# A change to a kernel

A Trainium2 kernel in Tile. Each change is traced through the code before it is run; then its result is given, and at the end why.

## The inputs

From the reference program:

~~~python
kernel_name = 'mk_xattn_ffn_d1_seqx_r4_f78b94'
~~~

The reference program's inputs, by name, type and shape:

~~~text
x: float32 [4, 512, 256]
ctx_1024: float32 [4, 1024, 256]
mask_BxS2_ik0: int32 [4, 1024]
L0_xattn_w_q: float32 [256, 256]
L0_xattn_w_k: float32 [256, 256]
L0_xattn_w_v: float32 [256, 256]
L0_xattn_w_o: float32 [256, 256]
L0_ffn_ln1_weight: float32 [256]
L0_ffn_ln1_bias: float32 [256]
L0_ffn_ln2_weight: float32 [256]
L0_ffn_ln2_bias: float32 [256]
L0_ffn_qkv_weight: float32 [384, 256]
L0_ffn_proj_weight: float32 [256, 256]
L0_ffn_router_weight: float32 [8, 256]
L0_ffn_moe_w1: float32 [8, 256, 512]
L0_ffn_moe_w2: float32 [8, 512, 256]
~~~

## The kernel

This version passes the check below. Parts that the changes do not touch are left out, as marked.

~~~python
from contextlib import ExitStack
import concourse.bass as bass
import concourse.tile as tile
from concourse import mybir
from concourse._compat import with_exitstack
F32 = mybir.dt.float32
I32 = mybir.dt.int32
AF = mybir.ActivationFunctionType
ALU = mybir.AluOpType
AX = mybir.AxisListType
PSUM = bass.MemoryType.PSUM
ENGINE = mybir.EngineType
P = 128
B, S, SK, D = 4, 512, 1024, 256
H, DK, KVH, REP = 16, 16, 4, 4
E, F = 8, 512
NQT = S // P
NKC = SK // P
NC = H // 4
KC = D // P
M = B * NC
EPS = 1e-5
SCALE = 0.25
# ... lines 24 to 33 stand in the diff
C_FOLD = C_ROPE + SK
C_ID = C_FOLD + P
# ... lines 36 to 42 left out
class Plan:
    def __init__(self):
        self.pieces = []
    def add(self, cost, first, last, f, *args, behind=None, lag=1, also=None):
        waits = [(n, l) for n, l in ((behind, lag), (also, 1)) if n is not None]
        self.pieces.append([cost, first, last, f, args, waits, None])
        return len(self.pieces) - 1
    def chain(self, first, last, pieces, behind=None):
        slack = last - first - sum(lag for _, lag, _, _ in pieces)
        at = first
        for n, (cost, lag, f, args) in enumerate(pieces):
            at += lag
            behind = self.add(
                cost, at, at + max(slack * (n + 1) // len(pieces), 0), f, *args, behind=behind, lag=lag
            )
        return behind
    def spread(self, start, end):
        steps = {T: [] for T in range(start, end)}
        left = sorted(range(len(self.pieces)), key=lambda n: (self.pieces[n][2], n))
        for T in range(start, end):
# ... lines 63 to 67 left out
            for n in list(left):
                cost, first, last, f, args, waits, _ = self.pieces[n]
                done = [(self.pieces[k][6], lag) for k, lag in waits]
# ... lines 71 to 76 left out
        assert not left, [self.pieces[n] for n in left]
# ... lines 78 to 100 left out
):
    nc = tc.nc
    keep = ctx.enter_context(tc.tile_pool(name="keep", bufs=1))
    k2 = ctx.enter_context(tc.tile_pool(name="k2", bufs=2))
    k3 = ctx.enter_context(tc.tile_pool(name="k3", bufs=3))
    psw = ctx.enter_context(tc.tile_pool(name="psw", bufs=4, space=PSUM))
    pss = ctx.enter_context(tc.tile_pool(name="pss", bufs=3, space=PSUM))
    pso = ctx.enter_context(tc.tile_pool(name="pso", bufs=1, space=PSUM))
    def bank(name):
        return psw.tile([P, 512], F32, tag="w", name=name)
    ident = keep.tile([P, P], F32, name="ident")
    rank = keep.tile([P, E], F32, name="rank")
    xt = keep.tile([P, B, NQT, D], F32, name="xt")
    wo_sb = keep.tile([P, KC, D], F32, name="wo_sb")
    qkv_sb = keep.tile([P, KC, 384], F32, name="qkv_sb")
    proj_sb = keep.tile([P, KC, D], F32, name="proj_sb")
# ... lines 117 to 122 stand in the diff
        nc.gpsimd.tensor_tensor(r, v, power.to_broadcast([P, n]), ALU.pow)
        return r
# ... lines 125 to 129 left out
    def statistics(src, n, tag, name):
        st = k2.tile([P, n, 6], F32, tag=f"st{tag}", name=f"st{name}")
        mv = k2.tile([P, n, 2], F32, tag=f"mv{tag}", name=f"mv{name}")
# ... lines 133 to 136 left out
    def transposed(dst, src, name, weight=None):
        ps = bank(name)
# ... lines 139 to 159 left out
        for _, count in pattern:
# ... lines 161 to 166 left out
    table = tc.dram_tile([E * TOKENS, ROW], F32, name="table")
    filled, scattered, padded = [], [], []
# ... lines 169 to 176 left out
        before = named["before"] = keep.tile([P, P], F32, name="before")
# ... lines 178 to 200 left out
    def after(inst, others):
        for o in others:
            tc.add_manual_dep(
                inst.ins,
                o.ins.name,
                mybir.DependencyInfo(mybir.DependencyClass.Sync, mybir.DependencyReason.DATA),
                reason="rows of a table",
            )
    keys, values, norms = {}, {}, {}
    HALF = 2 * H
    def norms_of(b):
        mv = statistics(lambda i: xt[:, b, i, :], NQT, "n", f"n{b}")
# ... lines 213 to 218 left out
        norms[b] = mv, flat, power_of(flat, 2 * NQT, "n", f"n{b}")
    def norms_end(b):
        mv, flat, r = norms[b]
        newton(flat, r, 2 * NQT, "n", f"n{b}")
        both = k2.tile([P, NQT], F32, tag="both", name=f"both{b}")
# ... lines 224 to 250 stand in the diff
        yield
        if h == 0:
            keys[b] = keep.tile([P, NQT, KVH * DK], F32, tag=f"keys{b}", name=f"keys{b}")
            values[b] = keep.tile([P, NQT, KVH * DK], F32, tag=f"values{b}", name=f"values{b}")
        q = k2.tile([P, 2, D], F32, tag="q", name=f"q{n}", bufs=1)
        for i in range(2):
            ps = bank(f"psq{n}_{i}")
            for c in range(KC):
                nc.tensor.matmul(
                    ps[:, :384],
                    hT[:, c, i * P : (i + 1) * P],
                    qkv_sb[:, c, :],
                    start=(c == 0),
# ... lines 264 to 271 stand in the diff
                kv[j][:, t0 : t0 + 2, :]
                .rearrange("p t (k d) -> p (t k) d", d=DK)
# ... lines 274 to 276 left out
        def grouped(x):
            return x.rearrange("p (k r) d -> p k r d", r=REP)
        if b == 0:
            yield
            yield
            yield
            at = k2.tile([P, HALF, DK], F32, tag="at", name=f"at{n}", bufs=1)
            nc.gpsimd.tensor_copy(grouped(at), of_batch(values, 0))
# ... lines 285 to 291 stand in the diff
                    grouped(pr[:, j]),
                    grouped(q.rearrange("p i (h d) -> p (i h) d", d=DK)),
                    of_batch(keys, j),
# ... lines 295 to 300 stand in the diff
            over = [P, b + 1, HALF]
# ... lines 302 to 307 stand in the diff
            nc.vector.reciprocal(top, top)
            nc.vector.tensor_tensor(sc, sc, top.unsqueeze(1).to_broadcast(over), ALU.mult)
            yield
            at = k2.tile([P, HALF, DK], F32, tag="at", name=f"at{n}", bufs=1)
# ... lines 312 to 318 stand in the diff
                    .unsqueeze(3)
# ... lines 320 to 328 stand in the diff
        yield
        h2 = k2.tile([P, 2, D], F32, tag="h2", name=f"h2{n}", bufs=1)
# ... lines 331 to 356 left out
        rows = k2.tile([P, 2, ROW], F32, tag="rows", name=f"rows{n}")
        for i in range(2):
            nc.vector.tensor_scalar(
# ... lines 360 to 365 stand in the diff
        ps = bank(f"psl{n}")
        for i in range(2):
            for c in range(KC):
# ... lines 369 to 376 left out
        lg = k2.tile(small, F32, tag="lg", name=f"lg{n}")
        m = k2.tile([P, 2, 1], F32, tag="m", name=f"m{n}")
# ... lines 379 to 384 stand in the diff
        nc.vector.reciprocal(m, m)
        nc.vector.tensor_tensor(lg, lg, m.to_broadcast(small), ALU.mult)
        cand = k2.tile(small, F32, tag="cand", name=f"cand{n}")
# ... lines 388 to 390 left out
        def largest(dst, src):
            nc.vector.tensor_reduce(m, src, AX.X, ALU.max)
            nc.vector.tensor_tensor(cand, src, m.to_broadcast(small), ALU.is_equal)
            nc.vector.tensor_tensor(cand, cand, ranks, ALU.mult)
# ... lines 395 to 400 stand in the diff
        nc.vector.tensor_tensor(chosen, picks[:, 0], picks[:, 1], ALU.add)
        nc.vector.tensor_tensor(rows[:, :, D : D + E], lg, chosen, ALU.mult)
# ... lines 403 to 408 stand in the diff
        nc.tensor.matmul(ps[:, E : 2 * E], before, chosen[:, 1, :], start=True, stop=False)
# ... lines 410 to 427 left out
        index = k2.tile([P, 2, 2], I32, tag="index", name=f"index{n}")
# ... lines 429 to 450 left out
        inst = nc.gpsimd.indirect_dma_start(
            out=table,
            out_offset=bass.IndirectOffsetOnAxis(ap=index, axis=0),
            in_=rows,
            in_offset=None,
            bounds_check=E * TOKENS - 1,
            oob_is_err=False,
        )
        tc.declare_no_dep(inst.ins, group=name, reason="each writes rows of its own")
# ... lines 460 to 463 left out
        spot = k2.tile(small, F32, tag="spot", name="spot", bufs=1)
        big = k2.tile(small, F32, tag="big", name="big", bufs=1)
        first = k2.tile(small, F32, tag="first", name="first", bufs=1)
# ... lines 467 to 473 left out
        index = k2.tile(small, I32, tag="pads", name="pads", bufs=1)
# ... lines 475 to 493 left out
    planned = {}
    def plan_list(pool, T, name, last):
        base, base0, count = named["base"], named["base0"], named["count"]
        n = pool.tile([P, E], F32, tag=f"ln{name}", name=f"ln{name}")
# ... lines 498 to 504 stand in the diff
            n.unsqueeze(2).to_broadcast(over),
# ... lines 506 to 512 left out
        end = pool.tile([P, 1], F32, tag=f"lend{name}", name=f"lend{name}")
# ... lines 514 to 525 left out
        hot = pool.tile([P, T, E], F32, tag=f"hot{T}", name=f"hot{name}")
# ... lines 527 to 546 left out
        at = pool.tile([P, 2, T], I32, tag=f"list{T}", name=f"list{name}")
        nc.vector.tensor_copy(at, sums)
        if last:
            valid = pool.tile([P, T], F32, tag="valid", name=f"valid{name}")
            nc.vector.tensor_scalar(valid, count[:, 0:T], end, None, ALU.is_le)
# ... lines 552 to 557 stand in the diff
    def divide(m):
        b, g = divmod(m, NC)
        if g == 0:
            on[b] = keep.tile([P, NQT, D], F32, tag="on", name=f"on{b}")
        ps = bank(f"psd{m}")
# ... lines 563 to 578 left out
    def project_o(b, t):
        h, i = divmod(t, 2)
        ps = bank(f"psp{b}_{t}")
# ... lines 582 to 589 left out
        nc.vector.tensor_tensor(xt[:, b, t, :], ps[:, 0:D], xt[:, b, t, :], ALU.add)
    halves = {(b, h): half(b, h) for b in range(B) for h in range(2)}
# ... lines 592 to 608 stand in the diff
            )
        nc.scalar.dma_start(out=ident, in_=consts[:, C_ID : C_ID + P])
        nc.scalar.dma_start(out=mask_sb, in_=mask.rearrange("b (k p) -> (b k) p", p=P))
# ... lines 612 to 626 left out
        for i, v in enumerate((ln1_w, ln1_b, ln2_w, ln2_b)):
# ... lines 628 to 640 stand in the diff
        kept = a1.tile([P, B * NKC], F32, name="kept")
# ... lines 642 to 648 stand in the diff
                ps[:, kc * 2 * DK : (kc + 1) * 2 * DK],
# ... lines 650 to 659 stand in the diff
            for i in range(2):
                engine.tensor_tensor(
                    r[:, :, i::2],
                    src[:, :, 1 - i :: 2],
                    over(f[:, DK + i : 2 * DK : 2]),
                    ALU.mult,
                )
# ... lines 667 to 673 stand in the diff
                kept[:, b * NKC : (b + 1) * NKC].unsqueeze(2).to_broadcast([P, NKC, 2 * DK]),
                ALU.mult,
# ... lines 676 to 679 left out
        def project_k(b, kc):
# ... lines 681 to 683 left out
            for c in range(KC):
                nc.tensor.matmul(
                    ps[:, 0:D],
                    context(b, kc, c),
                    wk_sb[:, c, :],
# ... lines 689 to 706 stand in the diff
                    spot[:, 4 * g : 4 * g + 4, :].rearrange("p j d -> p (j d)"),
# ... lines 708 to 714 stand in the diff
            for c in range(KC):
                nc.tensor.matmul(
                    ps[:, 0:D],
                    context(b, kc, c),
                    wv_sb[:, c, :],
                    start=(c == 0),
# ... lines 721 to 727 stand in the diff
            mv = statistics(lambda i: xt[:, b, i, :], NQT, "x", f"x{b}")
            v = k2.tile([P, NQT], F32, tag="vx", name=f"vx{b}")
            minus = k2.tile([P, NQT], F32, tag="minus", name=f"minus{b}")
# ... lines 731 to 733 left out
        def statistics_x_end(b):
            minus, v, r = xstat[b]
            newton(v, r, NQT, "x", f"x{b}")
# ... lines 737 to 743 stand in the diff
                engine.tensor_scalar(
                    xn[b, h][:, i, :],
                    xt[:, b, t, :],
                    minus[:, t : t + 1],
                    r[:, t : t + 1],
                    ALU.add,
# ... lines 750 to 761 stand in the diff
                    ps[:, 0:D],
                    xnT[b, h][:, c, i * P : (i + 1) * P],
                    wq_sb[:, c, :],
# ... lines 765 to 784 stand in the diff
                nc.vector.tensor_copy(q, ps)
            else:
                nc.scalar.copy(q, ps)
            (q2 if with_maximum else q1)[m] = q
        def maximum(m, c, j):
            b, g = divmod(m, NC)
            t, h = divmod(c, 2)
            if m not in mx:
                mx[m] = a2.tile([P, NQT, 4, 2], F32, tag="mx", name=f"mx{m}")
            rows = slice(32 * j, 32 * j + 32)
            ps = bank(f"psm{m}_{c}_{j}")
# ... lines 796 to 802 stand in the diff
            nc.vector.tensor_reduce(mx[m][:, t, j, h : h + 1], ps, AX.X, ALU.max)
# ... lines 804 to 818 stand in the diff
            )
            ex[m, kc, j] = a2.tile([P, S], F32, tag="ex", name=f"ex{m}_{kc}_{j}", bufs=8)
            nc.scalar.activation(ex[m, kc, j], ps, AF.Exp, scale=SCALE)
        def products(m, kc):
            b, g = divmod(m, NC)
            if kc == 0:
                av[m] = pso.tile([P, S], F32, tag="av", name=f"av{m}")
# ... lines 826 to 832 stand in the diff
                )
            if kc == NKC - 1:
                oraw[m] = k2.tile([P, S], F32, tag="oraw", name=f"oraw{m}", bufs=1)
                nc.scalar.copy(oraw[m], av[m])
# ... lines 837 to 842 left out
        plan = Plan()
        START, END = -AHEAD, 8 * M + 2
        divided = [plan.add(0.45, 8 * m + 9, 8 * m + 10, divide, m) for m in range(M)]
        for b in range(B):
            first = 32 * b - 32
            if b:
                turned = []
                for kc in range(NKC):
                    p = plan.add(
# ... lines 852 to 857 left out
                        also=turned[kc - KRING] if kc >= KRING else None,
                    )
                    turned.append(
                        plan.add(0.45, first, first + 6 + 11 * kc // 5, transpose_k, b, kc, behind=p, lag=2)
# ... lines 862 to 872 stand in the diff
                if kc == 3 and b + 1 < B:
                    plan.add(0, start, 32 * b + 2, load_ctx, b + 1, 1, behind=p, lag=0)
                if kc == 7 and b + 2 < B:
# ... lines 876 to 879 left out
            for h in range(2):
                q = plan.add(0.45, 32 * b + 34, 32 * b + 36 + h, transpose_o, b, h, behind=p)
                for t in (2 * h, 2 * h + 1):
# ... lines 883 to 894 stand in the diff
        for m in range(M):
            if m:
                plan.add(0.45, 8 * m - AHEAD - 7, 8 * m - AHEAD - 1, transpose_q, m, False)
# ... lines 898 to 900 left out
        for e in range(E):
            plan.add(0, 2 + 5 * e, 2 + 5 * e, fill, e)
# ... lines 903 to 912 stand in the diff
                project_k(0, kc)
# ... lines 914 to 918 left out
            if kc >= 2:
# ... lines 920 to 992 stand in the diff
            nc.tensor.matmul(
                ps,
                xT_of[k][:, c, :],
                w1_sb[:, bass.ds(where + c * F, F)],
# ... lines 997 to 1012 stand in the diff
                ps,
                hT_of[k][:, f * P : (f + 1) * P],
                w2_sb[:, bass.ds(weights_of[k] + f * D, D)],
# ... lines 1016 to 1063 stand in the diff
            yield
            for t in (2 * h, 2 * h + 1):
                project_o(B - 1, t)
            yield
        going = []
# ... lines 1069 to 1075 stand in the diff
                if next(g, StopIteration) is StopIteration:
                    going.remove(g)
# ... lines 1078 to 1092 stand in the diff
            n += 1
        else:
# ... lines 1095 to 1148 left out
def kernel(**inputs):
# ... lines 1150 to 1154 left out
    for name, a in _laid_out(inputs).items():
        a = np.ascontiguousarray(a)
        arrays[f"in_{name}_dram"] = a
        args.append(
            nc.dram_tensor(
# ... lines 1160 to 1162 left out
    args.append(nc.dram_tensor("out_0_dram", (B, S, D), F32, kind="ExternalOutput").ap())
# ... lines 1164 to 1167 left out
~~~

## The check

Each version is built for the chip and then run in the instruction-level simulator with its race detector on. The run must end, and the outputs must be finite and agree with the reference within bounds. A version can fail by a data race, a semaphore race, a deadlock, NaN or inf, wrong values, a read of memory that it has not written, or a refusal by the build. The simulator fills memory that was never written with NaN and refuses most reads of bytes that still belong to an earlier tile. Tile gives a tile its slot at its first write; tiles of one tag take their slots in the order in which the code first writes them, while other ready work may be reordered; a deadlock over slots is found when the kernel is built. The race detector takes semaphore waits and drains, with what follows from them, as order. Queue order serves between TensorE's matmuls and transposes, except in the row-tile case below; on another engine it does not order a compute instruction's write after an earlier compute instruction's read, whatever the distance. It also counts as data races, when nothing orders them, two engines on one PSUM bank and 32-partition quadrant, reads included; two matmuls from different row tiles of one tiling mode into one bank and quadrant; and two Pool instructions in which different Q7 cores both read or both write the same 16 partitions, the cores being counted from each operand's start partition. A wait on an engine's compute instruction covers its earlier compute instructions. Most reads of SBUF or PSUM bytes last written under another tensor's name are refused, padding included.

## Change 1, to the kernel above

~~~diff
--- before.py
+++ after.py
@@ -24,10 +24,12 @@
 MASKED = -40000.0
 AHEAD = 10
 VRING = 12
+KRING = 3
 ROW = D + E + 1
 TOKENS = B * S
 FAR = 1.0e6
 FIRST, SECOND = 9, 17
+SHARED = 2 * E * KC * F + FIRST * ROW + 2 * D + 2 * S + 3 * D
 LISTS = (FIRST, SECOND - FIRST, 39 - SECOND)
 ORDERED = {ENGINE.PE, ENGINE.Activation, ENGINE.DVE, ENGINE.Pool, ENGINE.SP}
 C_ROPE = 0
@@ -117,6 +119,35 @@
     router_sb = keep.tile([P, KC, E], F32, name="router_sb")
     ln_sb = keep.tile([P, 4, KC], F32, name="ln_sb")
     power = keep.tile([P, 1], F32, name="power")
+    shared = keep.tile([P, SHARED], F32, name="shared")
+    given = [0]
+    def part(n, size):
+        at = [given[0] + size * i for i in range(n)]
+        given[0] += n * size
+        return [shared[:, a : a + size] for a in at]
+    WEIGHTS = E * KC * F
+    SLOT = H * 2 * DK
+    [kT_even] = part(1, NC * SK)
+    ctx_ring = part(3, KC * 512)
+    w_ring = part(3, KC * D)
+    kaug_ring = part(KRING, SLOT)
+    [qaug_even] = part(1, NQT * SLOT)
+    vaug_last = part(VRING - NKC, SLOT)
+    [xn_all], [xnT_all] = part(1, 2 * D), part(1, 2 * D)
+    ra_ring, rb_ring = part(2, D), part(2, D)
+    assert given[0] == 2 * WEIGHTS
+    w1_sb, w2_sb = shared[:, 0:WEIGHTS], shared[:, WEIGHTS : 2 * WEIGHTS]
+    [rows_a] = part(1, FIRST * ROW)
+    qaug_odd = rows_a[:, 0 : NQT * SLOT]
+    ks_ring = xTe_ring = part(2, D)
+    q1_ring = h_ring = part(2, S)
+    y_ring = part(3, D)
+    kfac_ring, fac_all = y_ring[0:2], y_ring[2]
+    assert given[0] == SHARED
+    turns = {}
+    def turn(ring):
+        n = turns[id(ring)] = turns.get(id(ring), -1) + 1
+        return ring[n % len(ring)]
     nc.gpsimd.memset(power, -0.5)
     def power_of(v, n, tag, name):
         r = k2.tile([P, n], F32, tag=f"r{tag}", name=f"r{name}")
@@ -224,27 +255,43 @@
         back = k2.tile([P, NQT], F32, tag="back", name=f"back{b}")
         nc.vector.tensor_tensor(both, r[:, 0:NQT], r[:, NQT:], ALU.mult)
         nc.vector.tensor_tensor(back, flat[:, NQT:], r[:, NQT:], ALU.mult)
-        norms[b] = mv, both, back
+        minus = k2.tile([P, NQT], F32, tag="minus2", name=f"minus2{b}")
+        nc.vector.scalar_tensor_tensor(minus, mv[:, :, 0], -1.0, both, ALU.mult, ALU.mult)
+        norms[b] = mv, both, back, minus
     late = {}
     def products_of(name, b):
         if b < B - 1:
             return k2.tile([P, B - 1, HALF, DK], F32, tag="pr", name=name, bufs=1)
-        return late["pool"].tile([P, B, HALF, DK], F32, tag="prlast", name=name)
+        return late["pool"].tile([P, B, HALF, DK], F32, tag="prlast", name=name, bufs=2)
     def half(b, h):
         n = f"{b}_{h}"
+        last = b == B - 1
+        def pause(n=1):
+            return range(n if last else 0)
         if h == 0:
             norms_of(b)
         yield
+        for _ in pause(2):
+            yield
         if h == 0:
             norms_end(b)
-        mv, both, back = norms[b]
+        mv, both, back, minus = norms[b]
         t0 = 2 * h
         hn = k2.tile([P, 2, D], F32, tag="hn", name=f"hn{n}")
         for i in range(2):
             t = t0 + i
-            nc.vector.tensor_scalar(
-                hn[:, i, :], xt[:, b, t, :], mv[:, t, 0:1], both[:, t : t + 1], ALU.subtract, ALU.mult
-            )
+            if last:
+                nc.scalar.activation(
+                    hn[:, i, :],
+                    xt[:, b, t, :],
+                    AF.Identity,
+                    bias=minus[:, t : t + 1],
+                    scale=both[:, t : t + 1],
+                )
+            else:
+                nc.vector.tensor_scalar(
+                    hn[:, i, :], xt[:, b, t, :], mv[:, t, 0:1], both[:, t : t + 1], ALU.subtract, ALU.mult
+                )
         yield
         hT = wide(f"hT{n}")
         transposed(hT, lambda i: hn[:, i, :], f"psh{n}", 0)
@@ -264,8 +311,9 @@
                     stop=(c == KC - 1),
                 )
             nc.scalar.copy(q[:, i, :], ps[:, :D])
-            nc.vector.tensor_copy(keys[b][:, t0 + i, :], ps[:, D : D + KVH * DK])
-            nc.vector.tensor_copy(values[b][:, t0 + i, :], ps[:, D + KVH * DK : 384])
+            copy = nc.scalar.copy if last else nc.vector.tensor_copy
+            copy(keys[b][:, t0 + i, :], ps[:, D : D + KVH * DK])
+            copy(values[b][:, t0 + i, :], ps[:, D + KVH * DK : 384])
             yield
         def of_batch(kv, j):
             return (
@@ -285,7 +333,7 @@
             yield
         else:
             def engine(j):
-                return nc.vector if b == B - 1 and j % 2 else nc.gpsimd
+                return nc.vector if b >= 2 and j % 2 else nc.gpsimd
             pr = products_of(f"pr{n}", b)
             for j in range(b + 1):
                 engine(j).tensor_tensor(
@@ -295,6 +343,8 @@
                     ALU.mult,
                 )
             yield
+            for _ in pause():
+                yield
             sc = k2.tile([P, B, HALF], F32, tag="sc", name=f"sc{n}")[:, 0 : b + 1, :]
             top = k2.tile([P, HALF], F32, tag="top", name=f"top{n}")
             by_head = sc.rearrange("p j n -> p n j")
@@ -302,6 +352,8 @@
             nc.vector.tensor_reduce(sc, pr[:, 0 : b + 1], AX.X, ALU.add)
             nc.vector.tensor_reduce(top, by_head, AX.X, ALU.max)
             nc.vector.tensor_tensor(sc, sc, top.unsqueeze(1).to_broadcast(over), ALU.subtract)
+            for _ in pause(2):
+                yield
             nc.scalar.activation(sc, sc, AF.Exp, scale=SCALE)
             yield
             nc.vector.tensor_reduce(top, by_head, AX.X, ALU.add)
@@ -312,7 +364,7 @@
             pr = products_of(f"pv{n}", b)
             for j in range(b + 1):
                 engine(j).tensor_tensor(
-                    grouped(pr[:, j] if j else at),
+                    grouped(pr[:, j] if j or last else at),
                     of_batch(values, j),
                     sc[:, j, :]
                     .rearrange("p (k r) -> p k r", r=REP)
@@ -320,9 +372,20 @@
                     .to_broadcast([P, 2 * KVH, REP, DK]),
                     ALU.mult,
                 )
-            for j in range(1, b + 1):
-                (nc.vector if b == B - 1 else nc.gpsimd).tensor_tensor(at, at, pr[:, j], ALU.add)
-            yield
+            if last:
+                for _ in pause():
+                    yield
+                nc.vector.tensor_reduce(
+                    at.rearrange("p n d -> p (n d)"),
+                    pr.rearrange("p j n d -> p (n d) j"),
+                    AX.X,
+                    ALU.add,
+                )
+            for j in range(1, 1 if last else b + 1):
+                (nc.vector if b == 2 else nc.gpsimd).tensor_tensor(at, at, pr[:, j], ALU.add)
+            yield
+            for _ in pause(2):
+                yield
         aT = wide(f"aT{n}")
         rows_of = at.rearrange("p (i h) d -> p i (h d)", i=2)
         transposed(aT, lambda i: rows_of[:, i, :], f"psa{n}")
@@ -360,6 +423,8 @@
                 rows[:, i, 0:D], h2[:, i, :], mv2[:, i, 0:1], r[:, i : i + 1], ALU.subtract, ALU.mult
             )
         yield
+        for _ in pause():
+            yield
         xT = wide(f"xT{n}")
         transposed(xT, lambda i: rows[:, i, :], f"psx{n}", 2)
         yield
@@ -379,6 +444,8 @@
         lgs = ps[:, 0 : 2 * E].rearrange("p (i e) -> p i e", e=E)
         nc.vector.tensor_reduce(m, lgs, AX.X, ALU.max)
         nc.vector.tensor_tensor(lg, lgs, m.to_broadcast(small), ALU.subtract)
+        for _ in pause():
+            yield
         nc.scalar.activation(lg, lg, AF.Exp)
         yield
         nc.vector.tensor_reduce(m, lg, AX.X, ALU.add)
@@ -395,6 +462,8 @@
             nc.vector.tensor_reduce(m, cand, AX.X, ALU.max)
             nc.vector.tensor_tensor(dst, cand, m.to_broadcast(small), ALU.is_equal)
         largest(picks[:, 0], lg)
+        for _ in pause():
+            yield
         nc.vector.scalar_tensor_tensor(left, picks[:, 0], -2.0, lg, ALU.mult, ALU.add)
         largest(picks[:, 1], left)
         chosen = k2.tile(small, F32, tag="chosen", name=f"chosen{n}")
@@ -403,6 +472,8 @@
         token = named["token"]
         nc.gpsimd.tensor_copy(rows[:, :, D + E], token[:, NQT * b + t0 : NQT * b + t0 + 2])
         yield
+        for _ in pause():
+            yield
         base, before, ones = named["base"], named["before"], named["ones"]
         ps = bank(f"psr{n}")
         nc.tensor.matmul(ps[:, 0:E], before, chosen[:, 0, :], start=True, stop=True)
@@ -498,7 +569,7 @@
         nc.vector.tensor_tensor(n, base, base0, ALU.subtract)
         if last:
             nc.vector.tensor_scalar(n, n, float(P - 1), None, ALU.add)
-        ge = pool.tile([P, E, TOKENS // P], F32, tag=f"ge{name}", name=f"ge{name}")
+        ge = k2.tile([P, E, TOKENS // P], F32, tag="sc", name=f"ge{name}")
         over = [P, E, TOKENS // P]
         nc.vector.tensor_tensor(
             ge,
@@ -552,6 +623,41 @@
             nc.vector.tensor_tensor(hot, hot, valid.unsqueeze(2).to_broadcast(over), ALU.mult)
         planned[name] = hot, at
         yield
+    tiles, lists, gate, number = [], {}, {}, {}
+    def memory_of(name, what, shape, kind):
+        return (keep if name == "a" else late["pool"]).tile(
+            shape, kind, tag=f"{what}{name}", name=f"{what}{name}"
+        )
+    def load_list(name, T, memory):
+        hot, at = planned["c" if name == "d" else name]
+        at0 = FIRST if name == "d" else 0
+        hot = hot[:, at0 : at0 + T, :]
+        rows = memory.rearrange("p (t w) -> p t w", w=ROW)
+        first, end = {"a": (0, 16), "b": (16, 24), "c": (24, 32), "d": (0, 0)}[name]
+        for i in range(T):
+            n = at0 + i
+            row = nc.sync.value_load(at[0:1, 0, n : n + 1], min_val=0, max_val=E * TOKENS - P)
+            inst = nc.sync.dma_start(out=rows[:, i, :], in_=table[bass.ds(row, P), :])
+            if i == 0:
+                after(inst, scattered[first:end])
+            tiles.append((name, i, rows[:, i, :], at[0:1, 1, n : n + 1]))
+        gate[name] = memory_of(name, "gate", [P, T, 1], F32)
+        number[name] = memory_of(name, "number", [P, T, 1], I32)
+        lists[name] = rows, hot
+    def gates(name, i0, i1):
+        rows, hot = lists[name]
+        of = slice(i0, i1)
+        g8 = k2.tile([P, 9, E], F32, tag="g8", name=f"g8{name}{i0}", bufs=1)[:, 0 : i1 - i0, :]
+        nc.vector.tensor_tensor(g8, rows[:, of, D : D + E], hot[:, of, :], ALU.mult)
+        nc.vector.tensor_reduce(gate[name][:, of, 0], g8, AX.X, ALU.add)
+        nc.vector.tensor_copy(number[name][:, of, 0], rows[:, of, D + E])
+    def load_weights(e):
+        n = KC * F
+        for w_sb, source, width in ((w1_sb, moe_w1, F), (w2_sb, moe_w2, D)):
+            nc.sync.dma_start(
+                out=w_sb[:, e * n : (e + 1) * n].rearrange("p (c f) -> p c f", f=width),
+                in_=source[e].rearrange("(c p) f -> p c f", p=P),
+            )
     tc_order = tc.manual_schedule(engines=ORDERED)
     ctx.enter_context(tc_order)
     on, onT, oraw = {}, {}, {}
@@ -592,17 +698,18 @@
     with ExitStack() as actx:
         a1 = actx.enter_context(tc.tile_pool(name="a1", bufs=1))
         a2 = actx.enter_context(tc.tile_pool(name="a2", bufs=2))
-        wk_sb = a1.tile([P, KC, D], F32, name="wk_sb")
-        wq_sb = a1.tile([P, KC, D], F32, name="wq_sb")
-        wv_sb = a1.tile([P, KC, D], F32, name="wv_sb")
-        mask_sb = a1.tile([B * NKC, P], I32, name="mask_sb")
-        kT = a1.tile([P, 2, NC, SK], F32, name="kT")
-        rope = kT[0 : 2 * DK, 1, 0, :]
-        wkp = kT[:, 1, 1, :].rearrange("p (c g m) -> p c g m", c=KC, g=NC)
-        wqp = kT[:, 1, 2, :].rearrange("p (c g m) -> p c g m", c=KC, g=NC)
+        wk_sb, wq_sb, wv_sb = (w.rearrange("p (c m) -> p c m", c=KC) for w in w_ring)
+        mask_sb = xn_all[0 : B * NKC, 0:P].bitcast(I32)
+        kT = [
+            kT_even.rearrange("p (g m) -> p g m", g=NC),
+            a1.tile([P, NC, SK], F32, name="kT_odd"),
+        ]
+        rope = kT[1][0 : 2 * DK, 0, :]
+        wkp = kT[1][:, 1, :].rearrange("p (c g m) -> p c g m", c=KC, g=NC)
+        wqp = kT[1][:, 2, :].rearrange("p (c g m) -> p c g m", c=KC, g=NC)
         ctx_sb = {}
         def load_ctx(b, h):
-            ctx_sb[b, h] = a1.tile([P, KC, 512], F32, tag="ctx", name=f"ctx{b}_{h}", bufs=3)
+            ctx_sb[b, h] = turn(ctx_ring).rearrange("p (c s) -> p c s", c=KC)
             nc.sync.dma_start(
                 out=ctx_sb[b, h],
                 in_=ctxT[b].rearrange("(c p) s -> p c s", p=P)[:, :, h * 512 : (h + 1) * 512],
@@ -628,13 +735,18 @@
             nc.sync.dma_start(out=ln_sb[:, i, :], in_=v.rearrange("(c p) -> p c", p=P))
         nc.sync.dma_start(out=proj_sb, in_=proj_w.rearrange("(c p) m -> p c m", p=P))
         nc.sync.dma_start(out=router_sb, in_=router_w.rearrange("(c p) m -> p c m", p=P))
-        KRING = 3
-        kaug = a1.tile([P, KRING, H, 2 * DK], F32, name="kaug")
-        vaug = a1.tile([P, VRING, H, 2 * DK], F32, name="vaug")
-        qaug = a1.tile([P, 2, NQT, H, 2 * DK], F32, name="qaug")
-        nc.gpsimd.memset(kaug[:, :, :, DK:], 0.0)
-        nc.gpsimd.memset(kaug[:, :, :, DK : DK + 1], 1.0)
-        keep_ = a1.tile([B * NKC, P], F32, name="keep_")
+        def heads(x):
+            return x.rearrange("p (h d) -> p h d", d=2 * DK)
+        vaug_first = a1.tile([P, NKC, SLOT], F32, name="vaug")
+        kaug = [heads(x) for x in kaug_ring]
+        vaug = [heads(vaug_first[:, k, :]) for k in range(NKC)] + [heads(x) for x in vaug_last]
+        qaug = [
+            x.rearrange("p (t h d) -> p t h d", t=NQT, d=2 * DK) for x in (qaug_even, qaug_odd)
+        ]
+        for x in kaug:
+            nc.gpsimd.memset(x[:, :, DK:], 0.0)
+            nc.gpsimd.memset(x[:, :, DK : DK + 1], 1.0)
+        keep_ = xn_all[0 : B * NKC, P : 2 * P]
         nc.vector.tensor_scalar(keep_, mask_sb, 0.0, None, ALU.not_equal)
         ps = bank("psmask")
         nc.tensor.transpose(ps[:, 0 : B * NKC], keep_, ident[0 : B * NKC, 0 : B * NKC])
@@ -642,7 +754,7 @@
         nc.vector.tensor_copy(kept, ps[:, 0 : B * NKC])
         lost = a1.tile([P, B * NKC], F32, name="lost")
         nc.vector.tensor_scalar(lost, kept, 0.0, MASKED, ALU.is_equal, ALU.mult)
-        fac = a1.tile([P, NKC, 2 * DK], F32, name="fac")
+        fac = fac_all.rearrange("p (k d) -> p k d", d=2 * DK)
         ps = bank("psfac")
         for kc in range(NKC):
             nc.tensor.transpose(
@@ -650,10 +762,10 @@
                 rope[:, kc * P : (kc + 1) * P],
                 ident[0 : 2 * DK, 0 : 2 * DK],
             )
-        nc.vector.tensor_copy(fac.rearrange("p k d -> p (k d)"), ps[:, 0 : NKC * 2 * DK])
-        def rotate(engine, dst, src, f, name):
-            a = a2.tile([P, H, DK], F32, tag="ra", name=f"ra{name}")
-            r = a2.tile([P, H, DK], F32, tag="rb", name=f"rb{name}")
+        nc.vector.tensor_copy(fac_all, ps[:, 0 : NKC * 2 * DK])
+        def rotate(engine, dst, src, f):
+            a = turn(ra_ring).rearrange("p (h d) -> p h d", d=DK)
+            r = turn(rb_ring).rearrange("p (h d) -> p h d", d=DK)
             def over(x):
                 return x.unsqueeze(1).to_broadcast([P, H, x.shape[-1]])
             engine.tensor_tensor(a, src, over(f[:, 0:DK]), ALU.mult)
@@ -667,7 +779,7 @@
             engine.tensor_tensor(dst, a, r, ALU.add)
         kfac, xn, xnT, xstat = {}, {}, {}, {}
         def mask_batch(b):
-            kfac[b] = a2.tile([P, NKC, 2 * DK], F32, tag="kfac", name=f"kfac{b}")
+            kfac[b] = turn(kfac_ring).rearrange("p (k d) -> p k d", d=2 * DK)
             nc.gpsimd.tensor_tensor(
                 kfac[b],
                 fac,
@@ -689,18 +801,18 @@
                     start=(c == 0),
                     stop=(c == KC - 1),
                 )
-            ks = a2.tile([P, H, DK], F32, tag="ks", name=f"ks{b}_{kc}")
+            ks = turn(ks_ring).rearrange("p (h d) -> p h d", d=DK)
             nc.scalar.copy(ks, ps[:, 0:D].rearrange("p (h d) -> p h d", d=DK))
             n = b * NKC + kc
-            spot = kaug[:, n % KRING]
+            spot = kaug[n % KRING]
             engine = nc.vector if b == 0 and kc % 2 else nc.gpsimd
-            rotate(engine, spot[:, :, 0:DK], ks, kfac[b][:, kc, :], f"k{b}_{kc}")
+            rotate(engine, spot[:, :, 0:DK], ks, kfac[b][:, kc, :])
             engine.tensor_copy(
                 spot[:, :, DK + 1], lost[:, n : n + 1].to_broadcast([P, H])
             )
         def transpose_k(b, kc):
             ps = bank(f"pskt{b}_{kc}")
-            spot = kaug[:, (b * NKC + kc) % KRING]
+            spot = kaug[(b * NKC + kc) % KRING]
             for g in range(NC):
                 nc.tensor.transpose(
                     ps[:, g * P : (g + 1) * P],
@@ -708,7 +820,7 @@
                     ident,
                 )
             nc.scalar.copy(
-                kT[:, b % 2, :, kc * P : (kc + 1) * P], ps.rearrange("p (g m) -> p g m", m=P)
+                kT[b % 2][:, :, kc * P : (kc + 1) * P], ps.rearrange("p (g m) -> p g m", m=P)
             )
         def project_v(b, kc):
             ps = bank(f"psv{b}_{kc}")
@@ -721,7 +833,7 @@
                     stop=(c == KC - 1),
                 )
             nc.scalar.copy(
-                vaug[:, (b * NKC + kc) % VRING, :, 0:DK],
+                vaug[(b * NKC + kc) % VRING][:, :, 0:DK],
                 ps[:, 0:D].rearrange("p (h d) -> p h d", d=DK),
             )
         def statistics_x(b):
@@ -737,7 +849,7 @@
             xstat[b] = minus, r
         def normalize_x(b, h):
             minus, r = xstat[b]
-            xn[b, h] = a2.tile([P, 2, D], F32, tag="xn", name=f"xn{b}_{h}", bufs=1)
+            xn[b, h] = xn_all.rearrange("p (i d) -> p i d", d=D)
             for i in range(2):
                 t = 2 * h + i
                 engine = nc.vector if b == 0 else nc.gpsimd
@@ -750,12 +862,12 @@
                     ALU.mult,
                 )
         def transpose_x(b, h):
-            xnT[b, h] = a2.tile([P, KC, 2 * P], F32, tag="xnT", name=f"xnT{b}_{h}", bufs=1)
+            xnT[b, h] = xnT_all.rearrange("p (c m) -> p c m", c=KC)
             transposed(xnT[b, h], lambda i: xn[b, h][:, i, :], f"psx{b}_{h}")
         def project_q(b, t):
             h, i = divmod(t, 2)
             if t == 0:
-                nc.gpsimd.memset(qaug[:, b % 2, :, :, DK : DK + 1], 0.0)
+                nc.gpsimd.memset(qaug[b % 2][:, :, :, DK : DK + 1], 0.0)
             ps = bank(f"psq{b}_{t}")
             for c in range(KC):
                 nc.tensor.matmul(
@@ -765,20 +877,20 @@
                     start=(c == 0),
                     stop=(c == KC - 1),
                 )
-            qs = a2.tile([P, H, DK], F32, tag="ks", name=f"qs{b}_{t}")
+            qs = turn(ks_ring).rearrange("p (h d) -> p h d", d=DK)
             nc.scalar.copy(qs, ps[:, 0:D].rearrange("p (h d) -> p h d", d=DK))
             engine = nc.vector if b == 0 and t % 2 else nc.gpsimd
-            rotate(engine, qaug[:, b % 2, t, :, 0:DK], qs, fac[:, t, :], f"q{b}_{t}")
+            rotate(engine, qaug[b % 2][:, t, :, 0:DK], qs, fac[:, t, :])
         q1, q2, mx, av, ex = {}, {}, {}, {}, {}
         def transpose_q(m, with_maximum):
             b, g = divmod(m, NC)
             name = f"qt{1 + with_maximum}_{m}"
-            q = a2.tile([P, S], F32, tag=f"q{1 + with_maximum}", name=name)
+            q = a2.tile([P, S], F32, tag="q2", name=name) if with_maximum else turn(q1_ring)
             ps = bank(f"ps{name}")
             for t in range(NQT):
                 nc.tensor.transpose(
                     ps[:, t * P : (t + 1) * P],
-                    qaug[:, b % 2, t, 4 * g : 4 * g + 4, :].rearrange("p j d -> p (j d)"),
+                    qaug[b % 2][:, t, 4 * g : 4 * g + 4, :].rearrange("p j d -> p (j d)"),
                     ident,
                 )
             if with_maximum:
@@ -796,7 +908,7 @@
             nc.tensor.matmul(
                 ps,
                 q1[m][rows, t * P : (t + 1) * P],
-                kT[rows, b % 2, g, h * 512 : (h + 1) * 512],
+                kT[b % 2][rows, g, h * 512 : (h + 1) * 512],
                 start=True,
                 stop=True,
             )
@@ -804,15 +916,16 @@
         def maxima_done(m):
             b, g = divmod(m, NC)
             nc.vector.tensor_reduce(
-                qaug[:, b % 2, :, 4 * g : 4 * g + 4, DK], mx[m], AX.X, ALU.max, negate=True
-            )
-        def numerators(m, kc, j):
+                qaug[b % 2][:, :, 4 * g : 4 * g + 4, DK], mx[m], AX.X, ALU.max, negate=True
+            )
+        def numerators(m, kc, j, own=True):
             b, g = divmod(m, NC)
             rows = slice(32 * j, 32 * j + 32)
-            ps = pss.tile([P, 512], F32, tag="s", name=f"pss{m}_{kc}_{j}")
+            name = f"pss{m}_{kc}_{j}"
+            ps = pss.tile([P, 512], F32, tag="s", name=name) if own else bank(name)
             nc.tensor.matmul(
                 ps,
-                kT[rows, b % 2, g, kc * P : (kc + 1) * P],
+                kT[b % 2][rows, g, kc * P : (kc + 1) * P],
                 q2[m][rows, :],
                 start=True,
                 stop=True,
@@ -826,7 +939,7 @@
             for j in range(4):
                 nc.tensor.matmul(
                     av[m][32 * j : 32 * j + 32, :],
-                    vaug[:, (b * NKC + kc) % VRING, 4 * g + j, :],
+                    vaug[(b * NKC + kc) % VRING][:, 4 * g + j, :],
                     ex.pop((m, kc, j)),
                     start=(kc == 0),
                     stop=(kc == NKC - 1),
@@ -862,11 +975,15 @@
                     )
                 p = plan.add(0, first + 1, first + 1, statistics_x, b)
                 p = plan.add(0, first + 3, first + 3, statistics_x_end, b, behind=p)
+                q = None
                 for h in range(2):
                     p = plan.add(0, first + 4, first + 10 + 3 * h, normalize_x, b, h, behind=p)
-                    p = plan.add(0.45, first, first + 12 + 3 * h, transpose_x, b, h, behind=p, lag=2)
+                    turned_x = p = plan.add(
+                        0.45, first, first + 12 + 3 * h, transpose_x, b, h, behind=p, lag=2, also=q
+                    )
                     for t in (2 * h, 2 * h + 1):
-                        p = plan.add(0.86, first, first + 13 + 3 * h + t % 2, project_q, b, t, behind=p)
+                        q = p = plan.add(0.86, first, first + 13 + 3 * h + t % 2, project_q, b, t, behind=p)
+                    p = turned_x
             for kc in range(NKC):
                 start = max(32 * b - 32 - 2 + kc if kc < 4 else 32 * b - 6 + kc - 4, START + 1)
                 p = plan.add(0.86, start, 32 * b + kc - 2, project_v, b, kc)
@@ -883,12 +1000,13 @@
                     p = plan.add(0.86, 32 * b + 35, 32 * b + 38 + h, project_o, b, t, behind=q)
             if b + 1 < B:
                 for h in range(2):
-                    start = 32 * b + 40 + 4 * h
+                    start = 32 * b + (40 if b < 2 else 39) + 4 * h
                     parts = PARTS[:-2] + PADS + PARTS[-2:] if b + h == 0 else PARTS
                     parts = [(cost, lag, next, (halves[b, h], None)) for cost, lag in parts]
-                    if b == 2:
-                        parts = parts[: 17 - 4 * h]
-                    p = plan.chain(start, start + (28 if b < 2 else 20), parts, behind=p)
+                    if b == 2 and h == 1:
+                        parts = parts[:-3]
+                    last = start + 28 if b < 2 else END - 2 + h
+                    p = plan.chain(start, last, parts, behind=p)
                     p = None
                     if b == 1 and h == 1:
                         lists_due = len(plan.pieces) - 1
@@ -903,10 +1021,13 @@
         first_list = plan_list(keep, FIRST, "a", False)
         p = lists_due
         for n in range(3):
-            p = plan.add(0, START, END - 2, next, first_list, None, behind=p)
+            p = plan.add(0, START, END - 10, next, first_list, None, behind=p)
+        p = plan.add(0, 8 * M - 8, END - 1, load_list, "a", FIRST, rows_a, behind=p)
+        for e in range(E):
+            plan.add(0, 8 * M - 30 + 2 * e, 8 * M - 29 + 2 * e, load_weights, e)
         steps = plan.spread(START, END)
-        nc.gpsimd.memset(qaug[:, 0, :, :, DK:], 0.0)
-        nc.gpsimd.memset(qaug[:, 0, :, :, DK + 1 : DK + 2], 1.0)
+        nc.gpsimd.memset(qaug[0][:, :, :, DK:], 0.0)
+        nc.gpsimd.memset(qaug[0][:, :, :, DK + 1 : DK + 2], 1.0)
         compact(wk_sb, wkp)
         for kc in range(NKC + 2):
             if kc < NKC:
@@ -920,73 +1041,57 @@
                 transpose_k(0, kc - 2)
         for h in range(2):
             normalize_x(0, h)
-        for h in range(2):
             transpose_x(0, h)
-        for t in range(NQT):
-            project_q(0, t)
-        nc.gpsimd.memset(vaug[:, :, :, DK:], 1.0)
-        nc.gpsimd.memset(qaug[:, 1, :, :, DK:], 0.0)
-        nc.gpsimd.memset(qaug[:, 1, :, :, DK + 1 : DK + 2], 1.0)
+            for t in (2 * h, 2 * h + 1):
+                project_q(0, t)
+        for v in vaug:
+            nc.gpsimd.memset(v[:, :, DK:], 1.0)
+        nc.gpsimd.memset(qaug[1][:, :, :, DK:], 0.0)
+        nc.gpsimd.memset(qaug[1][:, :, :, DK + 1 : DK + 2], 1.0)
         transpose_q(0, False)
         for T in range(START, END):
             n, kc = divmod(T, 8)
             m, c = divmod(T + AHEAD, 8)
-            for half_ in range(2):
+            if m >= M:
+                for j in range(4):
+                    if n < M:
+                        numerators(n, kc, j, own=j < 2)
+                if T - 1 < 8 * M:
+                    products(*divmod(T - 1, 8))
+            for half_ in range(2 if m < M else 0):
                 for i in range(2):
-                    if m < M and T >= 0:
+                    if T >= 0:
                         maximum(m, c, 2 * i + half_)
-                    if m < M and T < 0 and half_ == 0:
+                    if T < 0 and half_ == 0:
                         maximum(m, c, 2 * i)
                         maximum(m, c, 2 * i + 1)
-                    if 0 <= n < M:
+                    if n >= 0:
                         numerators(n, kc, 2 * i + 1 - half_)
-                if half_ == 0 and 0 <= T - 1 < 8 * M:
+                if half_ == 0 and T >= 1:
                     products(*divmod(T - 1, 8))
             if m < M and c == 7:
                 maxima_done(m)
             for f, args in steps.get(T, ()):
                 f(*args)
     epool = ctx.enter_context(tc.tile_pool(name="experts", bufs=1))
-    e2 = ctx.enter_context(tc.tile_pool(name="experts2", bufs=2))
     late["pool"] = epool
-    w1_sb = epool.tile([P, E * KC * F], F32, name="w1_sb")
-    w2_sb = epool.tile([P, E * (F // P) * D], F32, name="w2_sb")
-    def load_weights(w_sb, source, width):
-        for e in range(E):
-            n = KC * F
-            nc.sync.dma_start(
-                out=w_sb[:, e * n : (e + 1) * n].rearrange("p (c f) -> p c f", f=width),
-                in_=source[e].rearrange("(c p) f -> p c f", p=P),
-            )
-    load_weights(w1_sb, moe_w1, F)
-    tiles = []
-    def load_tiles(hot, at, T, scatters):
-        for i in range(T):
-            k = len(tiles)
-            row = nc.sync.value_load(at[0:1, 0, i : i + 1], min_val=0, max_val=E * TOKENS - P)
-            x = epool.tile([P, ROW], F32, tag="rowsin", name=f"rowsin{k}", bufs=LISTS[2])
-            inst = nc.sync.dma_start(out=x, in_=table[bass.ds(row, P), :])
-            if i == 0:
-                after(inst, scatters)
-            tiles.append((x, hot[:, i, :], at[0:1, 1, i : i + 1]))
     xT_of, weights_of, h_of, hT_of = {}, {}, {}, {}
     def expert_x(k):
-        x = tiles[k][0]
+        name, i, x, _ = tiles[k]
         ps = bank(f"psxe{k}")
         for c in range(KC):
             nc.tensor.transpose(ps[:, c * P : (c + 1) * P], x[:, c * P : (c + 1) * P], ident)
-        xT_of[k] = e2.tile([P, KC, P], F32, tag="xTe", name=f"xTe{k}")
+        xT_of[k] = turn(xTe_ring).rearrange("p (c m) -> p c m", c=KC)
         for c in range(KC):
-            nc.vector.tensor_scalar(
+            nc.scalar.activation(
                 xT_of[k][:, c, :],
                 ps[:, c * P : (c + 1) * P],
-                ln_sb[:, 2, c : c + 1],
-                ln_sb[:, 3, c : c + 1],
-                ALU.mult,
-                ALU.add,
+                AF.Identity,
+                bias=ln_sb[:, 3, c : c + 1],
+                scale=ln_sb[:, 2, c : c + 1],
             )
     def expert_up(k):
-        where = nc.tensor.value_load(tiles[k][2], min_val=0, max_val=(E - 1) * KC * F)
+        where = nc.tensor.value_load(tiles[k][3], min_val=0, max_val=(E - 1) * KC * F)
         weights_of[k] = where
         ps = pss.tile([P, F], F32, tag="s", name=f"psu{k}")
         for c in range(KC):
@@ -997,16 +1102,16 @@
                 start=(c == 0),
                 stop=(c == KC - 1),
             )
-        h_of[k] = e2.tile([P, F], F32, tag="h", name=f"h{k}")
+        h_of[k] = turn(h_ring)
         nc.scalar.activation(h_of[k], ps, AF.Gelu_apprx_tanh)
     def expert_h(k):
         ps = pss.tile([P, F], F32, tag="s", name=f"psg{k}")
         for f in range(F // P):
             nc.tensor.transpose(ps[:, f * P : (f + 1) * P], h_of[k][:, f * P : (f + 1) * P], ident)
-        hT_of[k] = e2.tile([P, F], F32, tag="hTe", name=f"hTe{k}")
-        nc.vector.tensor_copy(hT_of[k], ps)
+        hT_of[k] = epool.tile([P, F], F32, tag="hTe", name=f"hTe{k}", bufs=2)
+        nc.scalar.copy(hT_of[k], ps)
     def expert_down(k):
-        x, hot, _ = tiles[k]
+        name, i, _, _ = tiles[k]
         ps = pso.tile([P, 512], F32, tag="av", name=f"psy{k}")[:, 0:D]
         for f in range(F // P):
             nc.tensor.matmul(
@@ -1016,48 +1121,34 @@
                 start=(f == 0),
                 stop=(f == F // P - 1),
             )
-        g8 = e2.tile([P, E], F32, tag="g8", name=f"g8_{k}")
-        g = e2.tile([P, 1], F32, tag="g1", name=f"g1_{k}")
-        number = e2.tile([P, 1], I32, tag="number", name=f"number{k}")
-        nc.vector.tensor_tensor(g8, x[:, D : D + E], hot, ALU.mult)
-        nc.vector.tensor_reduce(g, g8, AX.X, ALU.add)
-        nc.vector.tensor_copy(number, x[:, D + E : D + E + 1])
-        y = e2.tile([P, D], F32, tag="y", name=f"y{k}")
-        nc.vector.tensor_scalar(y, ps, g, None, ALU.mult)
+        y = turn(y_ring)
+        nc.scalar.activation(y, ps, AF.Copy, scale=gate[name][:, i, :])
         nc.gpsimd.indirect_dma_start(
             out=out.rearrange("b s d -> (b s) d"),
-            out_offset=bass.IndirectOffsetOnAxis(ap=number, axis=0),
+            out_offset=bass.IndirectOffsetOnAxis(ap=number[name][:, i, :], axis=0),
             in_=y,
             in_offset=None,
             bounds_check=TOKENS - 1,
             oob_is_err=True,
             compute_op=ALU.add,
         )
-    slots = []
+    ENDS = {"a": (FIRST,), "b": (LISTS[1],), "c": (2, FIRST), "d": (5, LISTS[2] - FIRST)}
     def expert_slot(n, between=lambda: None):
-        for f, k in ((expert_x, n), (expert_up, n - 1), (expert_h, n - 2), (expert_down, n - 3)):
+        for f, k in ((expert_h, n - 2), (expert_up, n - 1), (expert_x, n), (expert_down, n - 3)):
             if 0 <= k < len(tiles):
                 f(k)
-            if f in (expert_up, expert_down):
+                name, i = tiles[k][0:2]
+                starts = (0,) + ENDS[name]
+                if f is expert_up and i in starts:
+                    gates(name, i, starts[starts.index(i) + 1])
+            if f is not expert_h:
                 between()
-    done_scatters = [0]
-    def load_list(name, T):
-        load_tiles(*planned[name], T, scattered[done_scatters[0] :])
-        done_scatters[0] = len(scattered)
-    n_first = 4 * 4
-    load_tiles(*planned["a"], FIRST, scattered[:n_first])
-    load_weights(w2_sb, moe_w2, D)
     def second():
-        first, other = halves[2, 0], halves[2, 1]
-        going = [first, other]
-        while going:
-            for g in list(going):
-                if next(g, StopIteration) is StopIteration:
-                    going.remove(g)
+        for _ in halves[2, 1]:
             yield
         for _ in plan_list(epool, LISTS[1], "b", False):
             yield
-        load_tiles(*planned["b"], LISTS[1], scattered[n_first : n_first + 8])
+        load_list("b", LISTS[1], epool.tile([P, LISTS[1] * ROW], F32, name="rows_b"))
     def third():
         for h in range(2):
             transpose_o(B - 1, h)
@@ -1069,7 +1160,7 @@
         waiting = [halves[B - 1, h] for h in range(2)]
         n = 0
         while waiting or going:
-            if waiting and n % 3 == 0:
+            if waiting and n % 6 == 0:
                 going.append(waiting.pop(0))
             n += 1
             for g in list(going):
@@ -1078,15 +1169,15 @@
             yield
         for _ in plan_list(epool, LISTS[2], "c", True):
             yield
-        load_tiles(*planned["c"], LISTS[2], scattered[n_first + 8 :])
+        load_list("c", FIRST, rows_a)
+        rest = LISTS[2] - FIRST
+        load_list("d", rest, epool.tile([P, rest * ROW], F32, name="rows_d"))
     behind = [third(), second()]
     def between():
         for g in list(behind):
             if next(g, StopIteration) is StopIteration:
                 behind.remove(g)
     n = 0
-    between()
-    between()
     while behind or n < len(tiles) + 3:
         if n < len(tiles) or not behind:
             expert_slot(n, between)
~~~

### Trace

1. Hunks in order.
 - Constants: `KRING`, `SHARED` added.
 - `shared` tile in `keep`, cut by `part`, with `turn` rings replacing pool tags (kT even, ctx, wk/wq/wv, kaug, qaug, vaug tail, xn, xnT, ra, rb, ks, q1, kfac, fac).
 - `half`: `minus`, `pause`, ScalarE normalisation and copies for the last batch, other engine choices, one `tensor_reduce` replacing adds, `prlast` with two buffers.
 - `plan_list`: `ge` moves to `k2` tag "sc".
 - `load_list`, `gates`, `load_weights` move ahead of the attention loop.
 - Attention setup re-indexed from tiles to lists.
 - `numerators` gets `own`.
 - Plan: `turned_x`, `also=q`, weights and list "a" planned early.
 - Prelude order, tail of the T loop, expert stages, `second`, `third`.

2. Layout of `shared` in floats: kT_even 0–4096, ctx 4096–7168, w_ring 7168–8704, kaug 8704–10240, qaug_even 10240–12288, vaug_last 12288–14336, xn to 14848, xnT to 15360, ra/rb to 16384. `WEIGHTS` is 8·2·512 = 8192, so the first assert holds. Then 2385 + 512 + 1024 + 768 gives 21073, equal to `SHARED`. qaug_odd needs 2048 of 2385. w2 needs 8·4·256 = 8192. All hold.

3. Space. `shared` is 84,292 bytes. It takes over about 98 KiB of a1 and a2 entries, of which kT_odd and eight vaug slots (32 KiB) stay. The attention phase is near its old total. The expert phase loses two 32 KiB weight tiles and gains a second prlast buffer, rows_b and rows_d; it stays below the attention phase. No pressure appears.

4. Names. Does any read meet bytes last written under another name? All rings are slices of the one tile `shared`, and `mask_sb` is a bitcast of it. The mask DMA, `keep_` and later `xn` share that name. Each ring slot is written by a copy, memset or DMA before its reader. `id(ring)` keys stay distinct because the lists stay alive.

5. Rings no longer release slots; emission order decides what a reader sees. xn and xnT have one region. `normalize_x(b,1)` is behind `turned_x`, so the old xn was already transposed. `transpose_x(b,1)` has `also=q`, the second `project_q` of half 0, so the old xnT was already read. The prelude interleaves likewise. Deadlines +12, 13, 14, 15, 16, 17 leave lag one each. This closes.

6. ra, rb and ks are written and read inside one function call, and q1, kfac and ctx keep their former depths. `kaug` still has `also=turned[kc - KRING]`. `fac_all` is y_ring[2], and y is first used after the attention loop. These close.

7. `load_weights(e)` runs at T = 98+2e to 99+2e and writes w1 at 1024e and w2 at 8192+1024e.
 - e=0..3, w1: kT_even. Its last reader is `numerators(11, 7, j)` at T=95. Closed.
 - e=4..6, w1: ctx, from T=106; e=7: wk and wq, from T=112. `project_v(3,7)` is due by 101. Closed.
 - w2 e=2,3: qaug_even, used for m ≤ 11, whose q2 is needed by T=88. Closed.
 - w2 e=4,5: vaug_last, slots 8–11, n=20..23, last read by `products(11,7)` at T=96. n=24..31 go to slots 0–7. Closed.
 - w2 e=6,7: xn, xnT, ra, rb, idle since about T=85.

8. w2 e=0 covers 8192–9216, which includes `wv_sb` at 8192–8704. `project_v(3, kc)` for kc=4..7 may start at 90, 91, 92, 93 and is due at 98, 99, 100, 101. Can a `project_v` be emitted after the load at 98 or 99, reading w2 as wv and giving wrong values? The windows overlap by declaration: no `behind` ties the load to it. Placement is by `spread`, sorted by deadline; its filling rule is left out. kc=4 precedes the load whenever they meet in one step. kc=5 to 7 have five or more steps before 98, after the batch-3 projections of k and q (due by 85) are gone. The printed lines neither force nor exclude a late placement. It stays a possible fault.

9. rows_a over qaug_odd: `load_list("a")` starts at T=120. `maxima_done(15)` is at T=117, and q2[15] must exist for `numerators(15,0,·)` at T=120, which precedes the steps of T=120. So the transpose of qaug_odd is emitted by 119. Closed.

10. Tail loop, T ≥ 118: four numerators, then products(T-1). ex has 8 buffers: four of T-1 and four of T. Those of T-2 were popped at T-1, so no slot cycle. j=2,3 take psw banks; each row tile writes its own tile. At T=128 n is 16, so only products(15,7); T=129 has none. Closed.

11. `ge` on tag "sc" (128 floats, equal to sc). Could it wait on an sc whose readers come later? List "a" follows half(1,1), due near 104, with cost 0, while half(2,0) starts near 104 and needs many parts to reach sc. List "b" comes after a few steps of `second`, before batch 3 reaches its sc. List "c" follows all halves. Two buffers suffice on these timings.

12. Batch 3: `at` is written by the reduce over j, since `j or last` sends every product to pr. The view "p (n d) j" has step 512 and keeps dim 0. `at` lives about four steps, under the six-step stagger; so do q and the two prlast slots. For b=2, `at` is written by Pool and added on VectorE under Tile's waits. Pauses are empty for b<3, so PARTS counts hold.

13. Operands: `AF.Identity` with [P,1] bias and scale computes both·x − mean·both, as before. The Trainium skill's ScalarE page gives an ACTIVATE `func(scale * in + bias)` with immediates or per-partition pointers, so `AF.Copy` with `scale=gate[name][:, i, :]` fits. PSUM is only read there, in fp32.

14. Expert pipeline: h(k) precedes up(k+1), up(k) precedes x(k+1), so xTe and h rings hold. hTe(k) is read by down(k) after h(k+1): two buffers. `gates` at up(k) precedes down(k) by two slots; ranges 9, 8, 2+7, 5+8 fit g8's 9. Lists: 22 = 9 + 13.

15. Reuse of rows_a by list "c": `third` must run two staggered halves with about twelve extra pauses plus a list, at three calls per slot, so well past slot 9. expert_x(0..8) and gates "a" come earlier. "d" has an empty `after`, but it is issued on sync behind the first load of "c", whose wait holds that queue; scatters 0–23 were waited for by "a" and "b" there. Closed.

16. Weighing: no certain fault was found. The riskiest new access is the w2 load for e=0 over `wv_sb` in step 8, closed only if `spread` places `project_v(3,5..7)` before it, as their starts of 91 to 93 allow. If not, the outcome would be wrong values. A pass is the likelier forecast.

Verdict before the run: it passes the check (chance of passing: 66 in 100).

### Result

The version passed the check. It also gave the right result on a Trainium2 chip.

## Why change 1 passed

A near version deadlocked:

~~~text
DeadlockException: Deadlock detected!
Tile pr3_1_7243 (needed by I-7245, InstTensorTensor from kernel.py::339) is waiting for a slot of tag 'prlast' of pool 'experts' (bufs=1); all of that tag's slots are held by pv3_0_7238.
If the tiles on a line above must be live at the same time, raise bufs= for their tag or give some of them another tag.
  line 1247, in kernel: with tile.TileContext(nc) as tc:
~~~

From that version to this one (the hunks that bear on the fault; 5 others are left out):

~~~diff
--- before.py
+++ after.py
@@ -263,5 +263,5 @@
         if b < B - 1:
             return k2.tile([P, B - 1, HALF, DK], F32, tag="pr", name=name, bufs=1)
-        return late["pool"].tile([P, B, HALF, DK], F32, tag="prlast", name=name)
+        return late["pool"].tile([P, B, HALF, DK], F32, tag="prlast", name=name, bufs=2)
     def half(b, h):
         n = f"{b}_{h}"
~~~

The tightest place is tag `prlast`. With the last batch's `pause` counts, one half writes `pr` on its call 8 and reads it on call 10. It writes `pv` on call 14 and, after `for _ in pause(): yield`, reduces it into `at` on call 15. `n % 6 == 0` starts `half(3,1)` six rounds after `half(3,0)`, so round 14 holds both the products of `pv3_0` and, after them, those of `pr3_1`; the reduce of `pv3_0` comes in round 15.

With one slot, `pr3_1` waits for the release of `pv3_0`, whose reader is written later in the order kept by `manual_schedule(engines=ORDERED)`. That is the near version's message: `pr3_1_7243` waits, `pv3_0_7238` holds. `bufs=2` gives `pr3_1` the other slot. `pv3_1`, in round 20, comes after both are read (rounds 15 and 16), so two suffice.

The kernel before the change also had one slot, but a stagger of three and no pauses. There `pr3_1` and `pv3_0` also fell in one round, 9, yet the products and adds of `pv3_0` stood in one call, finished before `pr3_1` was written.

The deciding rule, a deadlock over slots found at build, comes from the check's description and the message.

The trace in hindsight. The forecast was right. Step 12 came nearest but did not close the risk: "under the six-step stagger" compares lifetimes, a test that one slot would also meet, while `pr` and `pv` share the tag and are written exactly six calls apart. Step 3 is false in "about 98 KiB": the entries moved into `shared` add up to 82 KiB, against 82.3 KiB for `shared`; its conclusion stands. Step 4 is too narrow in "a copy, memset or DMA": `kfac`, `ra` and `rb` are written by `tensor_tensor` and `xn` by `tensor_scalar`; its conclusion stands as well. The other counts hold on recounting. Step 8 rested on the left-out filling rule of `spread`; the pass shows that in this build no wrong `wv_sb` values reached the output. Step 11 rested on estimated timings, and the finished build settles that no slot cycle arose. Step 16 named the `wv_sb` overlap as riskiest, not `prlast`.

To carry over. When pauses are added inside interleaved generators, list for each pool tag the round of every first write and last read across all the generators, and compare the largest number live at once with `bufs`, not each lifetime with the stagger.
